# A change to a kernel

A Trainium2 kernel in raw Bass. Each change is traced through the code before it is run; then its result is given, and at the end why.

## The inputs

From the reference program:

~~~python
kernel_name = 'mk_adaln_d1_jaxref_r2_1c199f'
~~~

The reference program's inputs, by name, type and shape:

~~~text
L0_attn_x: float32 [1, 8192, 512]
L0_attn_Wq: float32 [1024, 512]
L0_attn_Wk: float32 [1024, 512]
L0_attn_Wv: float32 [1024, 512]
L0_attn_Wo: float32 [512, 1024]
L0_attn_Wg: float32 [1024, 512]
L0_attn_Wog: float32 [1024, 512]
L0_attn_Wd: float32 [16, 512]
L0_attn_bd: float32 [16]
L0_attn_norm_w: float32 [1024]
L0_ffn_W_r: float32 [512, 512]
L0_ffn_W_k: float32 [512, 512]
L0_ffn_W_v: float32 [512, 512]
L0_ffn_mu_r: float32 [512]
L0_ffn_mu_k: float32 [512]
L0_c: float32 [1, 512]
L0_wmod: float32 [512, 3072]
~~~

## The kernel

This version passes the check below. Parts that the changes do not touch are left out, as marked.

~~~python
from contextlib import ExitStack
import concourse.bass as bass
from concourse import mybir
F32 = mybir.dt.float32
F32R = mybir.dt.float32r
ALU = mybir.AluOpType
ACT = mybir.ActivationFunctionType
P = 128
DM = 512
HID = 1024
H = 16
DH = HID // H
TOK = 8192
CH = 128
NC = 2
T = NC * CH
NT = TOK // T
KD = DM // P
NP = HID // P
# ... lines 20 to 22 left out
def hold(eng, sem, value):
    if isinstance(value, int) and value <= 0:
        return
    eng.wait_ge(sem, value)
# ... lines 27 to 38 left out
def prepare(nc, t, jobs, name, norm=None, x_first=None, first=None):
    NS, NB = 4, 4
    is_mod = [len(job) == 2 for job in jobs]
    before = lambda flags, n: sum(flags[:n])
    banks_before = lambda n: 4 * (n - before(is_mod, n))
    with ExitStack() as ctx:
        stage = [ctx.enter_context(nc.sbuf_tensor(f"{name}_stage{n}", [P, 4, 512], F32)) for n in range(NS)]
        sums = ctx.enter_context(nc.sbuf_tensor(f"{name}_sums", [P, 2, 512], F32))
        bank = [ctx.enter_context(nc.psum_tensor(f"{name}_ps{n}", [P, 512], F32)) for n in range(NB)]
# ... lines 48 to 112 left out
        def _(pool):
            if first:
                pool.wait_ge(s["filled"], 1)
                one = t["ones"][:, :]
                nc.gpsimd.affine_select(out=t["ident"][:, :], in_=one, compare_op=ALU.is_equal, fill=0.0, base=0,
                                        pattern=[[-1, P]], channel_multiplier=1)
                nc.gpsimd.affine_select(out=t["upto"][:, :], in_=one, compare_op=ALU.is_ge, fill=0.0, base=0,
                                        pattern=[[1, P]], channel_multiplier=-1)
                nc.gpsimd.affine_select(out=t["after"][:, :], in_=one, compare_op=ALU.is_gt, fill=0.0, base=0,
                                        pattern=[[-1, P]], channel_multiplier=1).then_inc(s["masks"], 1)
# ... lines 123 to 143 left out
        def _(dve):
# ... lines 145 to 150 left out
                nc.vector.tensor_scalar(silu[:, 1, :], silu[:, 0, :], 1.0, None, ALU.add).then_inc(s["one"], 1)
# ... lines 152 to 163 left out
            for n, job in enumerate(jobs):
# ... lines 165 to 182 left out
                if is_mod[n]:
                    m = before(is_mod, n)
                    dve.wait_ge(loaded[n % NS], 16 * (n // NS + 1))
                    for k in range(KD):
                        rows, weight = stage[n % NS][:, k, :], t["silu_c"][:, k:k + 1]
# ... lines 188 to 191 left out
                        else:
                            dve.wait_ge(s["sum"], KD * m + k)
                            nc.vector.scalar_tensor_tensor(out=sums[:, m % 2, :], in0=rows, scalar=weight, in1=sums[:, m % 2, :],
                                                           op0=ALU.mult, op1=ALU.add).then_inc(s["sum"], 1)
# ... lines 196 to 224 left out
def weight_steps(nc, t, jobs, s, loaded, stage, scaled, bank):
    NS, NB = len(stage), len(bank)
# ... lines 227 to 235 left out
        earlier = [m for m in range(n) if scales[m]]
# ... lines 237 to 255 left out
    def round_hi(act, n):
        for k, (hi, _, col_scale) in enumerate(jobs[n][2]):
# ... lines 258 to 262 left out
            if col_scale is None:
                nc.scalar.copy(hi, src[:, :]).then_inc(s["hi"], 1)
            else:
                nc.scalar.activation(hi, src[:, :], ACT.Copy, scale=col_scale).then_inc(s["hi"], 1)
    def rest_lo(dve, n):
        for k, (hi, lo, col_scale) in enumerate(jobs[n][2]):
# ... lines 269 to 272 left out
            else:
                nc.vector.scalar_tensor_tensor(out=lo, in0=src[:, :], scalar=col_scale, in1=hi.bitcast(F32),
                                               op0=ALU.mult, op1=ALU.subtract).then_inc(s["lo"], 1)
# ... lines 276 to 278 left out
USES = [(kind, b) for b in range(4) for kind in KINDS] + [("v", b) for b in range(4)]
# ... lines 280 to 284 left out
def attention_pass(nc, t, W, norm, h_parts, next_jobs, stage, h_next, h_loaded, wmod_v, x_v, o_v, h_v, cum_v, cum_b):
    with ExitStack() as ctx:
        def sb(name, shape, dt=F32):
            return ctx.enter_context(nc.sbuf_tensor(name, shape, dt))
# ... lines 289 to 291 left out
        hT, h_hi, h_lo = h_parts
        q = sb("q", [P, NP, T])
# ... lines 294 to 306 stand in the diff
        gate = sb("gate", [P, 2, T])
# ... lines 308 to 330 stand in the diff
        grow = [ctx.enter_context(nc.semaphore(f"a_grow{n}")) for n in range(2)]
        w_bank = [psJ[0], psJ[1], *(psT[:, n:n + 2, :].rearrange("p k t -> p (k t)") for n in (0, 2))]
# ... lines 333 to 337 left out
        def evacuated(eng, i, u):
# ... lines 339 to 342 left out
            kind, b = USES[u]
            if kind == "k":
                hold(eng, s["k"], NP * i + b + 1)
            else:
                hold(eng, s["by_act"], NA * i + BY_ACT.index(USES[u]) + 1)
        def proj_done(i, use):
# ... lines 349 to 359 stand in the diff
                         cum_b[i, 1, 2 * p:2 * p + 2, :].unsqueeze(1).to_broadcast([2, DH, T])
                         ).then_inc(grow[p % 2], 16)
        m_buffer = [m_rows, cum_rows[:, :, :, :].rearrange("p a b t -> p a (b t)")]
# ... lines 363 to 366 left out
        def store_o(sp, j, p):
            sp.wait_ge(s["o"], NP * j + p + 1)
            sp.dma_start(o_v[j, :, p, :, :], o[:, p % 2, :, :]).then_inc(store[p % 2], 16)
        def sp_tile(sp, i, gla, proj, prep, opens=False):
            j = i - 1
            for p in range(NP):
# ... lines 373 to 378 left out
                if gla and p + 4 < NP:
                    spread_rows(sp, j, p + 4)
                if gla and p + 2 < NP:
                    grow_rows(sp, j, p + 2)
# ... lines 383 to 389 stand in the diff
                        grow_rows(sp, i, pair)
                if gla and (p > 0 or not opens):
# ... lines 392 to 399 left out
                if not proj and p == 7:
                    for part, h in enumerate(h_next):
# ... lines 402 to 408 stand in the diff
                        sp.dma_start(h_v[i, :, part, :, :], h[:, :, :].bitcast(F32)).then_inc(s["h_kept"], 16)
        @block.sync
        def _(sp):
# ... lines 412 to 421 left out
            sp_tile(sp, NT, True, False, 0)
            store_o(sp, NT - 1, NP - 1)
# ... lines 424 to 436 stand in the diff
                    wh, wl = (a[:, k, at:at + n] for a in W["v0" if b < 4 else "v1"])
                    last = three_passes(nc, bank[:, 0:n], hh, hl, wh, wl, k == 0, k == KD - 1)
                else:
                    wh, wl = (a[:, k, b * P:(b + 1) * P] for a in W[kind])
                    last = three_passes(nc, bank[:, 0:T], wh, wl, h_hi[:, k, :], h_lo[:, k, :], k == 0, k == KD - 1)
                if k == 0 and turns_decay:
                    nc.tensor.transpose(psN, w_new[:, 0:2, :].rearrange("p a b -> p (a b)"),
                                        t["ident"][:, :]).then_inc(s["n_turned"], 1)
            last.then_inc(s["proj"], 1)
        def turn_x(pe, n):
            pe.wait_ge(s["xn"], NC * (n + 1))
            hold(pe, s["hT"], KD * n)
            hold(pe, s["w_new"], n - 1)
            for k in range(KD):
                for c in range(NC):
# ... lines 452 to 475 stand in the diff
            hold(pe, s["m_out"], m)
            for b in range(KD):
                last = nc.tensor.matmul(psM[:, b:b + 1], m_sums[:, b * P:(b + 1) * P], t["ones"][:, 0:1],
                                        start=True, stop=True)
            last.then_inc(s["m_read"], 1)
        def pe_tile(pe, i, gla, proj, prep, opens=False):
            j = i - 1
            for p in range(NP):
# ... lines 484 to 488 left out
                if gla:
                    pe.wait_ge(s["k"], n + 1)
                    hold(pe, s["prob"], n)
                    for c in range(NC):
                        last = nc.tensor.transpose(psX[:, c, :], kg[:, p, c * CH:(c + 1) * CH], t["ident"][:, :])
                    last.then_inc(s["kT"], 1)
# ... lines 495 to 533 stand in the diff
                if not proj and p >= 2:
                    turn_w(pe, p - 2)
                if p == 0 and gla:
                    project(j, "v", 5, pe)
                if p > 0 and proj:
                    project(i, "q", p - 1, pe)
                    if p == 6:
                        pe.wait_ge(s["w_new"], i + 1)
# ... lines 542 to 551 left out
        def _(pe):
# ... lines 553 to 555 left out
            with pe.Fori(2, NT - 2) as i:
                pe_tile(pe, i, True, True, 2)
            pe_tile(pe, NT - 2, True, True, 1)
# ... lines 559 to 565 stand in the diff
            for k in range(KD):
                act.wait_ge(s["xT"], KD * n + 2 * (k // 2) + 2)
                nc.scalar.activation(hT[:, k, :], psT[:, k, :], ACT.Identity, bias=t["mod"][:, SA, k:k + 1],
                                     scale=t["ca1"][:, k:k + 1]).then_inc(s["hT"], 1)
        def round_h(act, i):
# ... lines 571 to 573 left out
            for k in range(KD):
                nc.scalar.copy(h_hi[:, k, :], hT[:, k, :]).then_inc(s["h_hi"], 1)
        def copy_v(act, i, b):
# ... lines 577 to 586 left out
            last.then_inc(s["by_act"], 1)
        def copy_g(act, i, b):
            act.wait_ge(s["proj"], proj_done(i, ("g", b)))
            hold(act, s["k"], NP * i + b - 1)
            nc.scalar.activation(gate[:, b % 2, :], psJ[USES.index(("g", b)) % 2][:, 0:T], ACT.Tanh,
                                 scale=0.5).then_inc(s["by_act"], 1)
        def softplus(act, i):
            act.wait_ge(s["softin"], i + 1)
            nc.scalar.activation(zt[:, 0, :, :], zt[:, 2, :, :], ACT.Exp).then_inc(s["e1"], 1)
            act.wait_ge(s["e1"], i + 1)
            nc.scalar.activation(zt[:, 2, :, :], zt[:, 0, :, :], ACT.Ln, bias=1.0).then_inc(s["l"], 1)
        def copy_q(act, i, b):
            act.wait_ge(s["proj"], proj_done(i, ("q", b)))
            hold(act, s["score"], NP * (i - 1) + b + 1)
            hold(act, s["qg"], NP * (i - 1) + b + 1)
            nc.scalar.copy(q[:, b, :], psJ[USES.index(("q", b)) % 2][:, 0:T]).then_inc(s["by_act"], 1)
        def turn_decay(act, i):
# ... lines 604 to 610 stand in the diff
            hold(act, s["state"], n + 1 - NP)
            hold(act, s["gla"], n - 1)
            nc.scalar.copy(held[:, p % 2, :], state[:, p, :]).then_inc(s["held"], 1)
# ... lines 614 to 620 stand in the diff
                n = NP * j + p
                if gla:
                    act.wait_ge(s["mask"], n + 1)
                    hold(act, s["gla"], n - 1)
                    if p == 0:
# ... lines 626 to 632 stand in the diff
                    if p == 6 and proj:
                        turn_decay(act, i)
                    if p == 1:
# ... lines 636 to 663 left out
        def _(act):
            affine_h(act, 0)
            act.wait_ge(s["zero"], 1)
# ... lines 667 to 675 left out
        def norm_stats(dve, n):
# ... lines 677 to 686 left out
            nc.vector.tensor_scalar(var_eps[:, :], mv[:, :, 1], LN_EPS, None, ALU.add).then_inc(s["var_eps"], 1)
        def norm_x(dve, n):
            dve.wait_ge(s["rstd"], n + 1)
            for c in range(NC):
                nc.vector.tensor_scalar(x[:, c, :], x[:, c, :], mv[:, c, 0:1], rstd[:, c:c + 1], ALU.subtract,
                                        ALU.mult).then_inc(s["xn"], 1)
# ... lines 693 to 696 left out
        def gate_k(dve, i, b):
            dve.wait_ge(s["by_act"], act_done(i, ("g", b)))
            dve.wait_ge(s["proj"], proj_done(i, ("k", b)))
            hold(dve, s["score"], NP * (i - 1) + b + 1)
            nc.vector.scalar_tensor_tensor(out=kg[:, b, :], in0=gate[:, b % 2, :], scalar=1.0,
                                           in1=psJ[USES.index(("k", b)) % 2][:, 0:T], op0=ALU.add,
                                           op1=ALU.mult).then_inc(s["k"], 1)
        def grow_q(dve, j, p):
            n = NP * j + p
# ... lines 706 to 713 stand in the diff
            for k in range(KD):
                rows, weight = m_buffer[m % 2][:, k, :], t["silu_c"][:, k:k + 1]
                if k == 0:
                    nc.vector.tensor_scalar(m_sums[:, :], rows, weight, None, ALU.mult).then_inc(s["m_sum"], 1)
                else:
                    dve.wait_ge(s["m_sum"], KD * m + k)
                    nc.vector.scalar_tensor_tensor(out=m_sums[:, :], in0=rows, scalar=weight, in1=m_sums[:, :],
                                                   op0=ALU.mult, op1=ALU.add).then_inc(s["m_sum"], 1)
        def keep_mod(dve, m):
            v, g = MODS[m], t["mod"][:, MODS[m], :]
            dve.wait_ge(s["m_read"], m + 1)
            nc.vector.tensor_copy(g, psM).then_inc(s["m_out"], 1)
            dve.wait_ge(s["m_out"], m + 1)
            if v == CB:
                nc.vector.tensor_scalar(t["cb1"][:, :], g, 1.0, None, ALU.add)
            if v in (GA, GB):
                nc.vector.tensor_scalar(sign[:, 0, :], g, 0.0, 2.0, ALU.is_ge, ALU.mult)
                nc.vector.scalar_tensor_tensor(out=sign[:, 1, :], in0=g, scalar=-1.0, in1=g, op0=ALU.mult,
                                               op1=ALU.max).then_inc(s["gate"], 1)
                dve.wait_ge(s["gate"], 3 * m + 1)
                nc.vector.tensor_scalar(sign[:, 2, :], sign[:, 1, :], 0.25, None, ALU.max)
                nc.vector.tensor_scalar(sign[:, 3, :], sign[:, 0, :], -1.0, None, ALU.add).then_inc(s["gate"], 1)
                dve.wait_ge(s["gate"], 3 * m + 2)
# ... lines 737 to 742 stand in the diff
                n = NP * j + p
                if not gla and p - 1 in MOD_STEPS:
                    keep_mod(dve, MOD_STEPS.index(p - 1))
                if not gla and p in MOD_STEPS:
                    weigh_mod(dve, MOD_STEPS.index(p))
                if p == 5 and proj:
                    dve.wait_ge(s["by_act"], act_done(i, ("v", 3)))
                    nc.vector.tensor_tensor(zt[:, 1, :, :], zt[:, 0, :, :],
                                            t["bd"][:, :].unsqueeze(1).to_broadcast([P, NC, H]),
                                            ALU.add).then_inc(s["zb"], 1)
                    dve.wait_ge(s["zb"], i + 1)
                    nc.vector.scalar_tensor_tensor(out=zt[:, 2, :, :], in0=zt[:, 1, :, :], scalar=-1.0,
                                                   in1=zt[:, 1, :, :], op0=ALU.mult, op1=ALU.min).then_inc(s["softin"], 1)
                if gla:
                    if p == 0:
                        dve.wait_ge(s["cur"], i)
                    dve.wait_ge(s["kT"], n + 1)
                    hold(dve, s["inc"], n)
                    nc.vector.tensor_tensor(
                        kw[:, :, :].rearrange("p c (h d) -> p c h d", h=2),
                        psX.rearrange("p c (h d) -> p c h d", h=2),
                        w_cur[:, 2, :, 2 * p:2 * p + 2].unsqueeze(3).to_broadcast([P, NC, 2, DH]),
                        ALU.mult).then_inc(s["kw"], 1)
                    grow_q(dve, j, p)
                    if not proj and p >= 3:
# ... lines 768 to 781 stand in the diff
                if p == 5 and proj:
                    dve.wait_ge(s["l"], i + 1)
# ... lines 784 to 794 stand in the diff
                    norm_x(dve, i + 1)
                if p == 4 and prep > 1:
                    norm_stats(dve, i + 2)
                if p == 5 and prep > 1:
# ... lines 799 to 801 left out
            if proj:
                dve.wait_ge(s["w_new"], i + 1)
# ... lines 804 to 815 stand in the diff
            dve_tile(dve, 1, True, True, 2, True)
            with dve.Fori(2, NT - 2) as i:
                dve_tile(dve, i, True, True, 2)
            dve_tile(dve, NT - 2, True, True, 1)
            dve_tile(dve, NT - 1, True, True, 0)
# ... lines 821 to 841 stand in the diff
                    rsqrt(pool, i + 1)
                if p == 4 and prep > 1:
# ... lines 844 to 857 stand in the diff
            return ctx.enter_context(nc.sbuf_tensor(name, shape, dt))
        def ps(name, shape):
# ... lines 860 to 886 left out
        psT = ps("psT2", [P, KD, T])
# ... lines 888 to 890 left out
        psK = psW + psG
        s = signals(nc, ctx, "b", "xb ol og sg sq sum4 sum2 sum1 ss ve3 rstd3 z zh zl wo x1 "
                 "st2 mv2 ve2 rstd2 xn2 xT2 h2 prev mixr xr_hi xr prevk mixk xk_hi xk last rr rs kt relu k2 ka_hi ka "
                 "kv fin1 fin keep store zero")
        s["hl"] = h_loaded
        block = ctx.enter_context(nc.Block())
        def load_h(sp, i):
            for part, h in enumerate((h_hi, h_lo)):
# ... lines 899 to 908 stand in the diff
                hold(sp, s["keep"], i)
                sp.dma_start(x1[:, :, :], x_v[i]).then_inc(s["xb"], 16)
            if prep:
# ... lines 912 to 936 left out
        def rows_product(bank, a_hi, a_lo, w, c, half, blocks, ready=()):
            for k in range(blocks):
                for at, eng, sem, value in ready:
# ... lines 940 to 949 left out
        def pe_tile(pe, i, att, ffn, prep, behind=False):
# ... lines 951 to 968 left out
            if att:
# ... lines 970 to 972 left out
                    last = nc.tensor.matmul(psR[0][:, c:c + 1], sq[:, 0, c * CH:(c + 1) * CH], t["ones"][:, 0:1],
                                            start=True, stop=True)
                last.then_inc(s["ss"], 1)
                hold(pe, s["relu"], KD * j)
                for c in range(NC):
                    ready = [(2 * n, pe, s["zl"], 4 * i + n + 1) for n in range(4)]
                    rows_product(psW[c], z_hi, z_lo, W["o"], c, 0, NP, ready if c == 0 else ()).then_inc(s["wo"], 1)
# ... lines 980 to 986 left out
            if ffn:
# ... lines 988 to 997 left out
                for c in range(NC):
                    ready = [(k, pe, s["ka"], KD * j + k + 1) for k in range(KD)]
                    rows_product(psR[c], ra_hi, ra_lo, W["v2"], c, 0, KD, ready if c == 0 else ()).then_inc(s["kv"], 1)
# ... lines 1001 to 1092 left out
        def dve_tile(dve, i, att, ffn, prep):
            j = i - 1
            if att:
                dve.wait_ge(s["sq"], 2 * (i + 1))
                for n in range(4):
                    cols = o[:, 2 * n:2 * n + 2, :]
                    dve.wait_ge(s["sg"], 4 * i + n + 1)
                    nc.vector.tensor_tensor(cols, cols, og[:, n % 2, :, :], ALU.mult).then_inc(s["z"], 1)
# ... lines 1101 to 1104 left out
                nc.vector.tensor_scalar(var_eps[:, 1, :], psR[0][:, 0:NC], 1.0 / HID, RMS_EPS, ALU.mult,
                                        ALU.add).then_inc(s["ve3"], 1)
            if ffn:
# ... lines 1108 to 1114 left out
                nc.vector.tensor_copy(h2[:, :, 0:1], h2[:, :, T:T + 1]).then_inc(s["last"], 1)
            if att:
                dve.wait_ge(s["rstd3"], i + 1)
                dve.wait_ge(s["xb"], 16 * (i + 1))
                for c in range(NC):
                    dve.wait_ge(s["wo"], NC * i + c + 1)
                    nc.vector.scalar_tensor_tensor(out=x1[:, c, :], in0=psW[c][:, :], scalar=rstd[:, 1, c:c + 1],
                                                   in1=x1[:, c, :], op0=ALU.mult, op1=ALU.add).then_inc(s["x1"], 1)
# ... lines 1123 to 1134 left out
            if ffn:
                for c in range(NC):
                    dve.wait_ge(s["kv"], NC * j + c + 1)
                    nc.vector.tensor_tensor(r[:, c, :], psR[c][:, :], r[:, c, :], ALU.mult).then_inc(s["fin1"], 1)
                    dve.wait_ge(s["fin1"], NC * j + c + 1)
                    nc.vector.tensor_tensor(r[:, c, :], x1_old[:, c, :], r[:, c, :], ALU.add).then_inc(s["fin"], 1)
# ... lines 1141 to 1144 left out
        def _(dve):
            nc.vector.memset(h2[:, :, 0:1], 0.0).then_inc(s["zero"], 1)
            dve.wait_ge(s["zero"], 1)
# ... lines 1148 to 1154 left out
        def rsqrt(pool, which, n, ready, done):
            pool.wait_ge(ready, n + 1)
            nc.gpsimd.tensor_tensor(rstd[:, which, :], var_eps[:, which, :], t["minus_half"][:, 0:NC],
                                    ALU.pow).then_inc(done, 1)
        def pool_tile(pool, i, att, ffn, prep):
            if att:
                pool.wait_ge(s["sq"], 2 * (i + 1))
                nc.gpsimd.tensor_tensor(sq[:, 0:4, :], sq[:, 0:4, :], sq[:, 4:8, :], ALU.add).then_inc(s["sum4"], 1)
                pool.wait_ge(s["sum4"], i + 1)
                nc.gpsimd.tensor_tensor(sq[:, 0:2, :], sq[:, 0:2, :], sq[:, 2:4, :], ALU.add).then_inc(s["sum2"], 1)
                pool.wait_ge(s["sum2"], i + 1)
                nc.gpsimd.tensor_tensor(sq[:, 0, :], sq[:, 0, :], sq[:, 1, :], ALU.add).then_inc(s["sum1"], 1)
                rsqrt(pool, 1, i, s["ve3"], s["rstd3"])
                rsqrt(pool, 0, i, s["ve2"], s["rstd2"])
        @block.gpsimd
        def _(pool):
            pool_tile(pool, 0, True, False, True)
            pool_tile(pool, 1, True, True, True)
            with pool.Fori(2, NT - 1) as i:
                pool_tile(pool, i, True, True, True)
            pool_tile(pool, NT - 1, True, True, False)
def adaln_gla_block(nc, x, wq, wk, wv, wo, wg, wog, wd, bd, norm_w, w_r, w_k, w_v, mu_r, mu_k, c, wmod, out):
# ... lines 1177 to 1185 stand in the diff
    with ExitStack() as ctx:
        t = {}
        for name, shape, dt in (
            ("ones", [P, P], F32), ("ident", [P, P], F32), ("upto", [P, P], F32), ("after", [P, P], F32),
# ... lines 1190 to 1201 left out
        def rows(w, n):
            return w.rearrange("(n r p) d -> n p r d", r=4, p=P)[n]
        with ExitStack() as first:
            W = {name: pair(first, name, KD, HID) for name in "qgk"}
# ... lines 1206 to 1213 left out
            for name, w in (("q", wq), ("g", wg), ("k", wk), ("v", wv)):
                for n in range(2):
                    half = t["half"][:, 0:1] if name == "k" else None
                    into, at = (W[f"v{n}"], 0) if name == "v" else (W[name], n * 512)
# ... lines 1218 to 1222 left out
        with ExitStack() as second:
# ... lines 1224 to 1239 left out
            with ExitStack() as between:
                stage = [between.enter_context(nc.sbuf_tensor(f"w_stage{n}", [P, 4, 512], F32)) for n in range(3)]
# ... lines 1242 to 1262 left out
~~~

## The check

Each version is built for the chip and then run in the instruction-level simulator with its race detector on. The run must end, and the outputs must be finite and agree with the reference within bounds. A version can fail by a data race, a semaphore race, a deadlock, NaN or inf, wrong values, a read of memory that it has not written, or a refusal by the build. The simulator fills memory that was never written with NaN and refuses most reads of bytes that still belong to an earlier tile.

## Change 1, to the kernel above

~~~diff
--- before.py
+++ after.py
@@ -294,13 +294,13 @@
         kg = sb("kg", [P, NP, T])
         v = sb("v", [P, NC, HID])
         o = sb("o", [P, 2, NC, CH])
-        prob = sb("prob", [P, 2, 4, CH])
+        prob = sb("prob", [P, 2, 4, DH])
         g_raw = sb("g_raw", [P, NC * H])
         sb("q_filler", [P, 16])
         cum_rows = sb("cum_rows", [P, 4, 4, CH])
         state = sb("state", [P, NP, DH])
         held = sb("held", [P, 2, DH])
-        mid = sb("mid", [P, 2, DH])
+        mid = sb("mid", [P, 2, 3, DH])
         kw = sb("kw", [P, NC, P])
         qg = sb("qg", [P, 2, T])
         grown = sb("grown", [P, 2, T])
@@ -308,23 +308,27 @@
         stats, mv, var_eps, rstd = (norm[part][:, 0] for part in ("stats", "mv", "var_eps", "rstd"))
         zt = sb("zt", [P, 3, NC, H])
         cum_out = sb("cum_out", [2 * NC * H, CH])
-        w_new = sb("w_new", [P, 4, NC * H])
+        w_new = sb("w_new", [P, 5, NC * H])
         w_cur = sb("w_cur", [P, 3, NC, H])
-        w_all = sb("w_all", [P, NC, NP])
+        w_all = sb("w_all", [P, NC, 2, NP])
+        g_half = sb("g_half", [P, 2, NC * H])
+        later = sb("later", [P, DH])
         tick = sb("tick", [P, 2])
         m_rows = sb("m_rows", [P, KD, 512])
         m_sums = sb("m_sums", [P, 512])
         sign = sb("sign", [P, 4, KD])
         psB = ps("psB", [P, 2, 4, CH])
-        psS, psX, psK = psB[:, :, 0:2, :], psB[:, 0, 2:4, :], psB[:, 1, 2:4, 0:DH]
+        psS, psX = psB[:, :, 0, :], psB[:, 0, 2:4, :]
+        psK = psB[:, :, 1, :].rearrange("p b (c d) -> p b c d", c=NC)
         psP = ps("psP", [P, 2, 4, CH])
         psO, psN = psP[:, :, 0, :], psP[0:2 * NC * H, 0, 1, :]
         psJ = [ps(f"psJ{n}", [P, 512]) for n in range(2)]
         psT = ps("psT", [P, KD, T])
-        psC = psT[:, 1, NC * H:4 * NC * H]
+        psH = psP[:, :, 3, :]
+        psC = psT[:, 1, NC * H:5 * NC * H]
         psM = psP[:, 1, 2, 0:KD]
         s = signals(nc, ctx, "a", "xT hT h_hi h_lo h_kept zb softin e1 l soft g_raw cum w_new n_turned n_out n_rows "
-                 "m_sum m_read m_out gate cur proj by_act k e mask score prob kT kw inc mid state held qg gla o zero")
+                 "m_sum m_read m_out gate cur proj by_act k e mask score prob kT kw inc mid state held qg gla o_part o zero")
         s.update(norm["s"])
         store = [ctx.enter_context(nc.semaphore(f"a_store{n}")) for n in range(2)]
         spread = [ctx.enter_context(nc.semaphore(f"a_spread{n}")) for n in range(4)]
@@ -349,11 +353,14 @@
             return NU * i + USES.index(use) + 1
         def act_done(i, use):
             return NA * i + BY_ACT.index(use) + 1
+        def rows_of(p):
+            return cum_rows[:, p % 4, 0:2, :]
         def spread_rows(sp, i, p):
             hold(sp, s["e"], NP * i + p - 3)
-            sp.dma_start(cum_rows[:, p % 4, :, :].rearrange("p (h c) t -> p h (c t)", h=2),
-                         cum_b[i, 0, 2 * p:2 * p + 2, :].unsqueeze(0).to_broadcast([P, 2, T])
-                         ).then_inc(spread[p % 4], 16)
+            for b in range(2):
+                sp.dma_start(rows_of(p)[b * DH:(b + 1) * DH, :, :],
+                             cum_b[i, 0, 2 * p:2 * p + 2, b * CH:(b + 1) * CH].unsqueeze(0).to_broadcast([DH, 2, CH])
+                             ).then_inc(spread[p % 4], 16)
         def grow_rows(sp, i, p):
             hold(sp, s["qg"], NP * i + p - 1)
             sp.dma_start(grown[:, p % 2, :],
@@ -383,7 +390,7 @@
                 if p == 7 and not gla:
                     sp.wait_ge(s["m_sum"], KD * len(MODS))
                 if p == 7 and proj:
-                    sp.wait_ge(s["n_rows"], 16 * (i + 1))
+                    sp.wait_ge(s["n_rows"], 32 * (i + 1))
                     for pair in range(4):
                         spread_rows(sp, i, pair)
                     for pair in range(2):
@@ -402,7 +409,8 @@
                         sp.dma_start(h[:, :, :].bitcast(F32), h_v[0, :, part, :, :]).then_inc(h_loaded, 16)
                 if p == 6 and proj:
                     sp.wait_ge(s["n_out"], i + 1)
-                    sp.dma_start(cum_v[i], cum_out[:, :]).then_inc(s["n_rows"], 16)
+                    for b in range(2):
+                        sp.dma_start(cum_v[i, :, b, :, :], cum_out[:, b * DH:(b + 1) * DH]).then_inc(s["n_rows"], 16)
                 if p == 0 and proj:
                     sp.wait_ge(s["h_lo"], KD * (i + 1))
                     for part, h in enumerate((h_hi, h_lo)):
@@ -424,13 +432,15 @@
             for n in range(2):
                 sp.wait_ge(store[n], 16 * NP // 2 * NT)
             sp.wait_ge(s["h_kept"], 32 * NT)
-        def project(i, kind, b, pe, turns_decay=False):
+        def project(i, kind, b, pe, turns_decay=False, ready=None):
             u = USES.index((kind, b))
             bank = psJ[u % 2]
             evacuated(pe, i, u - 2)
             for k in range(KD):
                 if u == 0:
                     pe.wait_ge(s["h_lo"], KD * i + k + 1)
+                if ready and k == KD - 1:
+                    ready()
                 if kind == "v":
                     c, at, n = (b // 2, b % 2 * VZ, VZ) if b < 4 else (b - 4, 0, 512)
                     hh, hl = (a[:, k, c * CH:(c + 1) * CH] for a in (h_hi, h_lo))
@@ -452,24 +462,35 @@
                     last = nc.tensor.transpose(psT[:, k, c * CH:(c + 1) * CH], x[:, c, k * P:(k + 1) * P],
                                                t["ident"][:, :])
                 last.then_inc(s["xT"], 1)
-        def weigh_v(pe, n, p):
+        def o_ready(pe, n):
             pe.wait_ge(s["prob"], n + 1)
-            pe.wait_ge(s["mid"], n + 1)
+            pe.wait_ge(s["mid"], 3 * (n + 1))
             pe.wait_ge(s["held"], n + 1)
             pe.wait_ge(s["qg"], n + 1)
             hold(pe, s["o"], n)
-            for c in range(NC):
-                for h in range(2):
-                    side = (h + c) % 2
-                    nc.tensor.matmul(psO[side * DH:(side + 1) * DH, h, :], v[:, c, p * P + h * DH:p * P + (h + 1) * DH],
-                                     prob[:, p % 2, 2 * h + c, :], start=True, stop=False, tile_position=(0, side * DH))
+        def kv_ready(pe, j, p):
+            n = NP * j + p
+            pe.wait_ge(s["kw"], n + 1)
+            hold(pe, s["state"], n)
+            pe.wait_ge(s["by_act"], act_done(j, ("q", p)))
+            pe.wait_ge(s["by_act"], act_done(j, ("v", 5 if p > 3 else 3)))
+        def weigh_v(pe, p):
+            for h in range(2):
+                for b in range(2):
+                    for c in range(NC):
+                        nc.tensor.matmul(psO[c * DH:(c + 1) * DH, b, h * DH:(h + 1) * DH],
+                                         v[b * DH:(b + 1) * DH, c, p * P + h * DH:p * P + (h + 1) * DH],
+                                         prob[b * DH:(b + 1) * DH, p % 2, 2 * h + c, :], start=True, stop=True,
+                                         tile_position=(b * DH, c * DH))
         def add_held(pe, p):
-            for c, s_in in enumerate((held, mid)):
-                for h in range(2):
-                    r, side = slice(h * DH, (h + 1) * DH), (h + c) % 2
-                    last = nc.tensor.matmul(psO[side * DH:(side + 1) * DH, h, :], s_in[r, p % 2, :],
-                                            qg[r, p % 2, c * CH:(c + 1) * CH], start=False, stop=True,
-                                            tile_position=(h * DH, side * DH))
+            for b in range(2):
+                for c in range(NC):
+                    for h in range(2):
+                        r = slice(h * DH, (h + 1) * DH)
+                        s_in = mid[r, p % 2, 2 * c + b - 1, :] if c or b else held[r, p % 2, :]
+                        last = nc.tensor.matmul(psH[c * DH:(c + 1) * DH, h, b * DH:(b + 1) * DH], s_in,
+                                                qg[r, p % 2, c * CH + b * DH:c * CH + (b + 1) * DH], start=True, stop=True,
+                                                tile_position=(h * DH, c * DH))
             last.then_inc(s["gla"], 1)
         def finish_mod(pe, m):
             pe.wait_ge(s["m_sum"], KD * (m + 1))
@@ -495,39 +516,45 @@
                 if p == 6 and proj:
                     pe.wait_ge(s["g_raw"], i + 1)
                     pe.wait_ge(s["hT"], KD * (i + 2 if prep else i + 1))
-                    for n3, m in enumerate(("upto", "after", "ones")):
-                        last = nc.tensor.matmul(psC[:, n3 * NC * H:(n3 + 1) * NC * H], t[m][:, :], g_raw[:, :],
-                                                start=True, stop=True)
+                    for n3, m in enumerate(("upto", "after")):
+                        nc.tensor.matmul(psC[:, n3 * NC * H:(n3 + 1) * NC * H], t[m][:, :], g_raw[:, :],
+                                         start=True, stop=True)
+                    last = nc.tensor.matmul(psC[:, 2 * NC * H:4 * NC * H], t["ones"][:, :],
+                                            g_half[:, :, :].rearrange("p b n -> p (b n)"), start=True, stop=True)
                     last.then_inc(s["cum"], 1)
-                if p == 0 and gla:
-                    project(j, "v", 4, pe)
-                if p > 0 and proj:
-                    project(i, "g", p - 1, pe)
-                if gla:
-                    if p > 0 or not opens:
+                follows = p > 0 or not opens
+                def ready():
+                    if follows:
                         if p == 7 and proj:
                             pe.wait_ge(s["n_out"], i + 1)
-                        weigh_v(pe, n - 1, (p - 1) % NP)
-                    pe.wait_ge(s["kw"], n + 1)
-                    hold(pe, s["state"], n)
-                    pe.wait_ge(s["by_act"], act_done(j, ("q", p)))
-                    pe.wait_ge(s["by_act"], act_done(j, ("v", 5 if p > 3 else 3)))
+                        o_ready(pe, n - 1)
+                    kv_ready(pe, j, p)
+                if p == 0 and gla:
+                    project(j, "v", 4, pe, ready=ready)
+                elif proj and p > 0:
+                    project(i, "g", p - 1, pe, ready=ready if gla else None)
+                elif gla:
+                    ready()
+                if gla:
+                    if follows:
+                        weigh_v(pe, (p - 1) % NP)
                     for c in range(NC):
-                        for h in range(2):
-                            r = slice(h * DH, (h + 1) * DH)
-                            last = nc.tensor.matmul(psK[r, c, :], kw[:, c, r],
-                                                    v[:, c, p * P + h * DH:p * P + (h + 1) * DH],
-                                                    start=True, stop=True, tile_position=(0, h * DH))
+                        for b in range(2):
+                            for h in range(2):
+                                r, rows = slice(h * DH, (h + 1) * DH), slice(b * DH, (b + 1) * DH)
+                                last = nc.tensor.matmul(psK[r, b, c, :], kw[rows, c, r],
+                                                        v[rows, c, p * P + h * DH:p * P + (h + 1) * DH],
+                                                        start=True, stop=True, tile_position=(b * DH, h * DH))
                     last.then_inc(s["inc"], 1)
                     for c in range(NC):
                         for b in range(2):
                             for h in range(2):
                                 r, rows = slice(h * DH, (h + 1) * DH), slice(b * DH, (b + 1) * DH)
-                                last = nc.tensor.matmul(psS[rows, h, c, :], kg[r, p, c * CH + b * DH:c * CH + (b + 1) * DH],
-                                                        q[r, p, c * CH:(c + 1) * CH], start=True, stop=True,
-                                                        tile_position=(h * DH, b * DH))
+                                at = slice(c * CH + b * DH, c * CH + (b + 1) * DH)
+                                last = nc.tensor.matmul(psS[rows, h, c * DH:(c + 1) * DH], kg[r, p, at], q[r, p, at],
+                                                        start=True, stop=True, tile_position=(h * DH, b * DH))
                     last.then_inc(s["score"], 1)
-                    if p > 0 or not opens:
+                    if follows:
                         add_held(pe, (p - 1) % NP)
                 if not proj and p == 2:
                     pe.wait_ge(s["by_act"], NA * NT)
@@ -559,7 +586,8 @@
             pe_tile(pe, NT - 1, True, True, 0)
             pe_tile(pe, NT, True, False, 0)
             turn_w(pe, NW - 1)
-            weigh_v(pe, NP * NT - 1, NP - 1)
+            o_ready(pe, NP * NT - 1)
+            weigh_v(pe, NP - 1)
             add_held(pe, NP - 1)
         def affine_h(act, n):
             hold(act, s["h_lo"], KD * n)
@@ -604,7 +632,7 @@
             act.wait_ge(s["cum"], i + 1)
             hold(act, s["cur"], i)
             nc.scalar.activation(w_new[:, 0, :], psC[:, 0:NC * H], ACT.Copy, scale=-1.0)
-            nc.scalar.activation(w_new[:, 1:4, :], psC.rearrange("p (a b) -> p a b", a=3),
+            nc.scalar.activation(w_new[:, 1:5, :], psC.rearrange("p (a b) -> p a b", a=4),
                                  ACT.Exp).then_inc(s["w_new"], 1)
         def keep_state(act, j, p):
             n = NP * j + p
@@ -614,7 +642,7 @@
         def copy_o(act, n, p, j):
             act.wait_ge(s["gla"], n + 1)
             hold(act, store[p % 2], 16 * (NP // 2 * j + p // 2))
-            nc.scalar.copy(o[:, p % 2, :, :], psO[:, :, :]).then_inc(s["o"], 1)
+            nc.scalar.copy(o[:, p % 2, :, :], psH).then_inc(s["o_part"], 1)
         def act_tile(act, i, gla, proj, prep, opens=False):
             j = i - 1
             for p in range(NP):
@@ -626,7 +654,7 @@
                         act.wait_ge(s["cur"], i)
                     for c in range(NC):
                         for h in range(2):
-                            last = nc.scalar.activation(prob[:, p % 2, 2 * h + c, :], cum_rows[:, p % 4, 2 * h + c, :], ACT.Exp,
+                            last = nc.scalar.activation(prob[:, p % 2, 2 * h + c, :], rows_of(p)[:, h, c * DH:(c + 1) * DH], ACT.Exp,
                                                         bias=w_cur[:, 0, c, 2 * p + h:2 * p + h + 1], scale=-1.0)
                     last.then_inc(s["e"], 1)
                     keep_state(act, j, p)
@@ -706,8 +734,9 @@
             dve.wait_ge(s["by_act"], act_done(j, ("q", p)))
             dve.wait_ge(grow[p % 2], 16 * (NP // 2 * j + p // 2 + 1))
             hold(dve, s["gla"], n - 1)
-            nc.vector.tensor_tensor(qg[:, p % 2, :], q[:, p, :], grown[:, p % 2, :],
-                                    ALU.mult).then_inc(s["qg"], 1)
+            nc.vector.tensor_tensor(qg[:, p % 2, :].rearrange("p (c b t) -> p c b t", b=2, c=NC),
+                                    q[:, p, :].rearrange("p (c b t) -> p c b t", b=2, c=NC), grown[:, p % 2, :].rearrange(
+                "p (b c t) -> p c b t", b=2, c=NC), ALU.mult).then_inc(s["qg"], 1)
         def weigh_mod(dve, m):
             dve.wait_ge(m_loaded[m % 2], 16 * (m // 2 + 1))
             hold(dve, s["m_read"], m)
@@ -737,6 +766,11 @@
                 nc.vector.tensor_tensor(t["ga" if v == GA else "gb"][:, :], sign[:, 2, :], sign[:, 3, :],
                                         ALU.mult).then_inc(s["gate"], 1)
                 dve.wait_ge(s["gate"], 3 * m + 3)
+        def sum_o(dve, n, p):
+            dve.wait_ge(s["o_part"], n + 1)
+            nc.vector.tensor_tensor(o[:, p % 2, :, :].rearrange("p h (b t) -> p h b t", b=2),
+                                    o[:, p % 2, :, :].rearrange("p h (b t) -> p h b t", b=2),
+                                    psO.rearrange("p b (h t) -> p h b t", h=2), ALU.add).then_inc(s["o"], 1)
         def dve_tile(dve, i, gla, proj, prep, opens=False):
             j = i - 1
             for p in range(NP):
@@ -768,14 +802,19 @@
                         rest_w(dve, p - 3)
                     dve.wait_ge(s["score"], n + 1)
                     dve.wait_ge(s["held"], n + 1)
-                    nc.vector.scalar_tensor_tensor(out=mid[:, p % 2, :], in0=state[:, p, :], scalar=w_all[:, 0, p:p + 1],
-                                                   in1=psK[:, 0, :], op0=ALU.mult, op1=ALU.add).then_inc(s["mid"], 1)
-                    dve.wait_ge(s["mid"], n + 1)
-                    nc.vector.scalar_tensor_tensor(out=state[:, p, :], in0=mid[:, p % 2, :], scalar=w_all[:, 1, p:p + 1],
-                                                   in1=psK[:, 1, :], op0=ALU.mult, op1=ALU.add).then_inc(s["state"], 1)
+                    for m in range(4):
+                        c, b = m // 2, m % 2
+                        if m:
+                            dve.wait_ge(s["mid"], 3 * n + m)
+                        into, done = (mid[:, p % 2, m, :], s["mid"]) if m < 3 else (state[:, p, :], s["state"])
+                        nc.vector.scalar_tensor_tensor(out=into, in0=mid[:, p % 2, m - 1, :] if m else state[:, p, :],
+                                                       scalar=w_all[:, c, b, p:p + 1], in1=psK[:, b, c, :], op0=ALU.mult,
+                                                       op1=ALU.add).then_inc(done, 1)
                     dve.wait_ge(s["e"], n + 1)
-                    nc.vector.tensor_tensor(prob[:, p % 2, :, :].rearrange("p (h c) t -> p h c t", h=2),
-                                            prob[:, p % 2, :, :].rearrange("p (h c) t -> p h c t", h=2), psS, ALU.mult).then_inc(s["prob"], 1)
+                    pr = prob[:, p % 2, :, :].rearrange("p (h c) t -> p h (c t)", h=2)
+                    nc.vector.tensor_tensor(pr, pr, psS, ALU.mult).then_inc(s["prob"], 1)
+                if gla and (p > 0 or not opens):
+                    sum_o(dve, n - 1, (p - 1) % NP)
                 if p == 0 and proj:
                     for k in range(KD):
                         rest_h(dve, i, k)
@@ -784,11 +823,15 @@
                     nc.vector.scalar_tensor_tensor(out=zt[:, 0, :, :], in0=zt[:, 1, :, :], scalar=0.0, in1=zt[:, 2, :, :],
                                                    op0=ALU.max, op1=ALU.add).then_inc(s["soft"], 1)
                     dve.wait_ge(s["soft"], i + 1)
+                    for b in range(2):
+                        rows = slice(b * DH, (b + 1) * DH)
+                        nc.vector.tensor_scalar(g_half[rows, b, :].rearrange("p (h c) -> p c h", c=NC), zt[rows, 0, :, :],
+                                                -1.0, None, ALU.mult)
                     nc.vector.tensor_scalar(g_raw[:, :].rearrange("p (h c) -> p c h", c=NC), zt[:, 0, :, :], -1.0, None,
                                             ALU.mult).then_inc(s["g_raw"], 1)
                 if p == 6 and proj:
                     dve.wait_ge(s["n_turned"], i + 1)
-                    hold(dve, s["n_rows"], 16 * i)
+                    hold(dve, s["n_rows"], 32 * i)
                     nc.vector.tensor_copy(cum_out[:, :], psN).then_inc(s["n_out"], 1)
                 if p == 0 and not gla:
                     norm_stats(dve, i + 1)
@@ -804,12 +847,18 @@
                 hold(dve, s["state"], NP * i)
                 for h in range(2):
                     r = slice(h * DH, (h + 1) * DH)
-                    nc.vector.tensor_copy(w_all[r, :, :],
-                                          w_new[r, 3, :].rearrange("p (b h c) -> p h c b", c=NC, h=2)[:, h, :, :])
+                    nc.vector.tensor_copy(w_all[r, :, :, :],
+                                          w_new[r, 3:5, :].rearrange("p b (g h c) -> p h c b g", c=NC, h=2)[:, h, :, :, :])
                 nc.vector.tensor_copy(w_cur[:, :, :, :], w_new[:, 0:3, :].rearrange("p a (h c) -> p a c h", c=NC)).then_inc(s["cur"], 1)
                 gate_k(dve, i, NP - 1)
         @block.vector
         def _(dve):
+            nc.vector.memset(g_half[:, :, :], 0.0)
+            nc.vector.memset(t["upto"][0:DH, DH:P], 0.0)
+            nc.vector.memset(t["after"][DH:P, 0:DH], 0.0)
+            for b in range(2):
+                rows = slice(b * DH, (b + 1) * DH)
+                nc.vector.tensor_scalar(later[rows, :], t["upto"][rows, rows], -1.0, -1.0e30, ALU.add, ALU.mult)
             nc.vector.memset(state[:, :, :], 0.0).then_inc(s["zero"], 1)
             dve.wait_ge(s["zero"], 1)
             dve_tile(dve, 0, False, True, 2)
@@ -821,21 +870,22 @@
             dve_tile(dve, NT, True, False, 0)
             for n in (NW - 2, NW - 1):
                 rest_w(dve, n)
+            sum_o(dve, NP * NT - 1, NP - 1)
         def rsqrt(pool, n):
             pool.wait_ge(s["var_eps"], n + 1)
             nc.gpsimd.tensor_tensor(rstd[:, :], var_eps[:, :], t["minus_half"][:, 0:NC], ALU.pow).then_inc(s["rstd"], 1)
-        def mask_rows(pool, i, p, fill):
-            pool.wait_ge(spread[p % 4], 16 * (NP // 4 * i + p // 4 + 1))
+        def mask_rows(pool, i, p):
+            pool.wait_ge(spread[p % 4], 32 * (NP // 4 * i + p // 4 + 1))
             hold(pool, s["mask"], NP * i + p)
             nc.gpsimd.tensor_tensor(tick[:, 1:2], t["zeros"][:, :], t["zeros"][:, :], ALU.mult)
-            nc.gpsimd.affine_select(out=cum_rows[:, p % 4, :, :], in_=cum_rows[:, p % 4, :, :], compare_op=ALU.is_ge,
-                                    fill=fill, base=0, pattern=[[0, 4], [1, CH]],
-                                    channel_multiplier=-1).then_inc(s["mask"], 1)
-        def pool_tile(pool, i, gla, proj, prep, fill):
+            rows = rows_of(p).rearrange("p h (c t) -> p h c t", c=NC)
+            nc.gpsimd.tensor_tensor(rows, rows, later[:, :].unsqueeze(1).unsqueeze(1).to_broadcast([P, 2, NC, DH]),
+                                    ALU.add).then_inc(s["mask"], 1)
+        def pool_tile(pool, i, gla, proj, prep):
             j = i - 1
             for p in range(NP):
                 if gla:
-                    mask_rows(pool, j, p, fill)
+                    mask_rows(pool, j, p)
                 if not proj and 1 <= p <= NW and next_jobs[p - 1][1] is not None:
                     scale_w(pool, p - 1)
                 if p == 0 and not gla:
@@ -844,14 +894,14 @@
                     rsqrt(pool, i + 2)
         @block.gpsimd
         def _(pool):
-            far = pool.to_reg(1.0e30)
-            pool_tile(pool, 0, False, True, 2, far)
-            pool_tile(pool, 1, True, True, 2, far)
+            pool.wait_ge(s["zero"], 1)
+            pool_tile(pool, 0, False, True, 2)
+            pool_tile(pool, 1, True, True, 2)
             with pool.Fori(2, NT - 2) as i:
-                pool_tile(pool, i, True, True, 2, far)
-            pool_tile(pool, NT - 2, True, True, 1, far)
-            pool_tile(pool, NT - 1, True, True, 0, far)
-            pool_tile(pool, NT, True, False, 0, far)
+                pool_tile(pool, i, True, True, 2)
+            pool_tile(pool, NT - 2, True, True, 1)
+            pool_tile(pool, NT - 1, True, True, 0)
+            pool_tile(pool, NT, True, False, 0)
 def output_pass(nc, t, W, h_next, h_loaded, x_v, o_v, h_v, out_v):
     with ExitStack() as ctx:
         def sb(name, shape, dt=F32):
@@ -899,10 +949,9 @@
                 sp.dma_start(h[:, :, :].bitcast(F32), h_v[i, :, part, :, :]).then_inc(s["hl"], 16)
         def load_o(sp, i):
             for h in range(2):
-                for side in range(2):
-                    c = (h + side) % 2
+                for c in range(NC):
                     sp.dma_start(o[h * DH:(h + 1) * DH, :, c * CH:(c + 1) * CH],
-                                 o_v[i, side * DH:(side + 1) * DH, :, h, :]).then_inc(s["ol"], 16)
+                                 o_v[i, c * DH:(c + 1) * DH, :, h, :]).then_inc(s["ol"], 16)
         def sp_tile(sp, i, att, ffn, prep):
             j = i - 1
             if att:
@@ -1177,9 +1226,9 @@
     o_dram = nc.dram_tensor("o_dram", (NT, P, NP, T), F32).ap()
     x_v = x.rearrange("a (i c p) d -> (a i) p c d", c=NC, p=CH)
     out_v = out.rearrange("a (i c p) d -> (a i) p c d", c=NC, p=CH)
-    cum_dram = nc.dram_tensor("cum_dram", (NT, 2 * NC * H, CH), F32).ap()
-    cum_v = cum_dram
-    cum_b = cum_dram.rearrange("i (a h c) t -> i a h (c t)", a=2, c=NC)
+    cum_dram = nc.dram_tensor("cum_dram", (NT, 2 * H, T), F32).ap()
+    cum_v = cum_dram.rearrange("i (a c) (b d t) -> i a b c d t", c=1, b=2, d=NC)
+    cum_b = cum_dram.rearrange("i (a h) t -> i a h t", a=2)
     h_dram = nc.dram_tensor("h_dram", (NT, P, 2, KD * T), F32).ap()
     h_v = h_dram.rearrange("i p a (k t) -> i p a k t", k=KD)
     o_v = o_dram.rearrange("i p b (c t) -> i p b c t", c=NC)
~~~

### Trace

1. Hunks in order.
 - Buffers: `prob` becomes [P,2,4,64], `mid` [P,2,3,64], `w_new` 5 rows and `w_all` [P,NC,2,NP]. `g_half` and `later` are new.
 - PSUM: `psK` spans both psB banks, `psH` is psP slot 3, and `psC` has 128 columns. `o_part` is a new semaphore.
 - SP: two spread DMAs and two cum stores per use, so their counts become 32.
 - PE: waits move into `ready`, and matmuls become 64-row blocks.
 - ACT: 4 decay rows; `copy_o` reads psH.
 - DVE: permuted `grow_q`, four state steps, `sum_o`, `g_half`, `w_all`, initial memsets.
 - Pool: an add of `later` replaces affine_select.
 - DRAM: `cum_dram` is re-laid out and `load_o` re-indexed.

2. Space. `prob` -2048 bytes, `mid` +1024, `w_new` +128, `w_all` +64, `g_half` +256, `later` +256: net -320 bytes. PSUM stays at psB 2 + psP 2 + psJ 2 + psT 2 = 8 banks. psC is psT columns 288..415, inside bank 0.

3. Masks. `upto[k,m]` is 1 for m>=k, and zeroing `[0:64, 64:128]` restarts the cumulative sum at token 64. `after[k,m]` is 1 for k>m, and zeroing `[64:128, 0:64]` stops it at the half. `later` reads only diagonal blocks, disjoint from both memsets, so no same-engine read-after-write arises. Its value is (1-1)·-1e30 = 0 when allowed, and (0-1)·-1e30 = +1e30 when query < key. `scale=-1.0` in the exp turns that into 0. Pool waits for `zero` 1, attached to a later DVE instruction in a FIFO queue. PE first reads upto after `g_raw` 1, later still.

4. `g_half`. It is memset, then rewritten only after `dve.wait_ge(s["zero"], 1)`. Block b is nonzero only on rows of half b, so ones·g_half gives both half totals. Can DVE overwrite it while PE reads? The end of each tile has `dve.wait_ge(s["w_new"], i + 1)`, and w_new follows `cum`. Closed. `g_raw` is incremented by the instruction after the g_half writes.

5. w_new 0..4 are -cum, exp cum, exp after, exp total b0, exp total b1. The `w_all` view "p b (g h c) -> p h c b g" at [:,h] is [64,2,2,8], equal to its target; `w_all[:, c, b, p]` reads the exp of the right total.

6. DRAM layout. psN rows are a·32+head·2+c. Store b sends `cum_out[:, b*64:...]`, 64x64, to [32,1,2,64] in order (a head), c, t: flattened orders agree. Does the shape mismatch matter? `grow_rows` already sends [2,64,256] into [128,256], so mismatched shapes with equal counts can build. Each stored row is ordered (b c t). Spread takes columns b·128.. as (c t) onto partitions of half b, as the exp reads them. `grown` is viewed "p (b c t) -> p c b t", against q as (c b t): indices align, with three free dims like the existing kw operation.

7. DMA counts. n_rows: SP waits for 32(i+1), DVE holds 32i. Spread: two DMAs of 16 per use, Pool waits for 32·(use+1), a full total. Reuse of a slot waits for `e` of four pairs earlier, which follows its mask. No partial count is taken for completion.

8. Row tiles and banks. Two row tiles must not write one bank at once, the Trainium skill's PSUM page says. weigh_v has row tile b into psO bank b; add_held row tile h into psH bank h; psK row tile b into bank b; psS row tile h into bank h. In each, tile index equals bank. Every matmul has start=True into its own columns with nothing accumulated, so clearing bits does no harm.

9. psB between engines. `hold(pe, s["prob"], n)` precedes the kT transposes, and prob is DVE's last psB read of a pair. DVE's psX read ends at kw n+1, awaited before psK. DVE waits for `score` n+1 before mid, state and prob. Closed.

10. psP between engines. weigh_v for n-1 follows `hold(pe, s["o"], n)`, called with n-1, so sum_o of n-2 is done. ACT reads psH after gla; DVE reads psO after `o_part`, so they never overlap. DVE's psN copy comes after sum_o in its queue, and PE at p=7 waits for n_out. Could the psN transpose at p=6 meet copy_o or sum_o of pair 5? The lines after the w_new wait are left out; the older copy_o read the same two banks there. If they wait on `o`, that increment now comes after both reads. No printed line decides it.

11. State algebra. For m=0..2, mid m is the state after block 2c+b; add_held for (c,b) uses mid[2c+b-1], or held for (0,0). mid counts: pair 0 waits 1, 2, 3; pair n waits 3n+m; PE waits for 3(n+1). Reuse of mid and qg at n follows `hold(dve, s["gla"], n - 1)`, the release of n-2.

12. Output. psH is [c·64+d, h, (b t)] and psO [c·64+d, b, (h t)], permuted in sum_o to h b t. Only one input is PSUM. `load_o` takes rows c·64 and slot h into rows h·64, chunk c: matching. o[p%2] is rewritten after its store, which waited on `o` from sum_o.

13. Deadlock through `ready`. At p=0, v4 ends only after kw of this pair; kT was issued before, DVE needs cur i from the previous tile, and by_act (q,0) and (v,3) precede v4. At p=3, project g 2 waits for kw n+1, needing DVE to finish tick p=2, including sum_o(n-2), which needs gla n-1 from PE's tick 2. Done. At tick n, DVE's sum_o(n-1) needs copy_o after gla n, and PE reaches that with no further DVE result. Might ACT wait, before copy_o, on DVE work placed after sum_o? The visible head (mask, e, held, turn_decay) does not; the call's place is left out.
 - At p=6, turn_decay needs cum, issued by PE at the tick's start from g_raw of tick 5. Fine.
 - Tile 1 pair 0 skips o_ready, weigh_v and sum_o alike; the tail adds o_ready, weigh_v, add_held and sum_o for the last pair.

14. Weighing. No fault appears in layout, counts, tiles or values. The riskiest new access is sum_o's read of psO beside ACT's psH read and PE's next writes, closed by `dve.wait_ge(s["o_part"], n + 1)` and `hold(pe, s["o"], n)`. The remaining doubt is the unseen position of copy_o and of the psN wait. A pass is expected.

Verdict before the run: it passes the check (chance of passing: 82 in 100).

### Result

The version passed the check. It also gave the right result on a Trainium2 chip.

## Why change 1 passed

A near version failed with a data race:

~~~text
PsumBankConflict: PSUM bank conflict (core 0): PE WRITE(psP) and the earlier PE WRITE(psP) both use PSUM bank 3, partitions 0-31, and nothing orders them: the earlier instruction is PE instruction #588 and engine PE is only synchronized with PE instructions through #565. PSUM collision: two Tensor Engine matmuls from different row tiles (stationary operands at SBUF partitions 64 and 0, tiling mode 64x64) write the same PSUM bank quadrant (partitions 0-63 and 0-63) without ordering. The PE array runs different row tiles of one tiling mode concurrently; on trn2 this is NRT error 1004 (PSUM_COLLISION) at 4 or more fp32 columns per matmul and silently wrong sums at 1-2 columns.
[cut]
~~~

From that version to this one (the hunks that bear on the fault; 3 others are left out):

~~~diff
--- before.py
+++ after.py
@@ -325,8 +325,9 @@
         psJ = [ps(f"psJ{n}", [P, 512]) for n in range(2)]
         psT = ps("psT", [P, KD, T])
+        psH = psP[:, :, 3, :]
         psC = psT[:, 1, NC * H:5 * NC * H]
         psM = psP[:, 1, 2, 0:KD]
         s = signals(nc, ctx, "a", "xT hT h_hi h_lo h_kept zb softin e1 l soft g_raw cum w_new n_turned n_out n_rows "
-                 "m_sum m_read m_out gate cur proj by_act k e mask score prob kT kw inc mid state held qg gla o zero")
+                 "m_sum m_read m_out gate cur proj by_act k e mask score prob kT kw inc mid state held qg gla o_part o zero")
         s.update(norm["s"])
         store = [ctx.enter_context(nc.semaphore(f"a_store{n}")) for n in range(2)]
@@ -480,15 +481,16 @@
                         nc.tensor.matmul(psO[c * DH:(c + 1) * DH, b, h * DH:(h + 1) * DH],
                                          v[b * DH:(b + 1) * DH, c, p * P + h * DH:p * P + (h + 1) * DH],
-                                         prob[b * DH:(b + 1) * DH, p % 2, 2 * h + c, :], start=h == 0, stop=False,
+                                         prob[b * DH:(b + 1) * DH, p % 2, 2 * h + c, :], start=True, stop=True,
                                          tile_position=(b * DH, c * DH))
-        def add_held(pe, p, cross):
-            for h in range(2):
-                b, r = (h + cross) % 2, slice(h * DH, (h + 1) * DH)
+        def add_held(pe, p):
+            for b in range(2):
                 for c in range(NC):
-                    s_in = mid[r, p % 2, 2 * c + b - 1, :] if c or b else held[r, p % 2, :]
-                    last = nc.tensor.matmul(psO[c * DH:(c + 1) * DH, b, r], s_in,
-                                            qg[r, p % 2, c * CH + b * DH:c * CH + (b + 1) * DH], start=False, stop=cross == 1,
-                                            tile_position=(h * DH, c * DH))
-            return last
+                    for h in range(2):
+                        r = slice(h * DH, (h + 1) * DH)
+                        s_in = mid[r, p % 2, 2 * c + b - 1, :] if c or b else held[r, p % 2, :]
+                        last = nc.tensor.matmul(psH[c * DH:(c + 1) * DH, h, b * DH:(b + 1) * DH], s_in,
+                                                qg[r, p % 2, c * CH + b * DH:c * CH + (b + 1) * DH], start=True, stop=True,
+                                                tile_position=(h * DH, c * DH))
+            last.then_inc(s["gla"], 1)
         def finish_mod(pe, m):
             pe.wait_ge(s["m_sum"], KD * (m + 1))
@@ -537,5 +539,4 @@
                     if follows:
                         weigh_v(pe, (p - 1) % NP)
-                        add_held(pe, (p - 1) % NP, 0)
                     for c in range(NC):
                         for b in range(2):
@@ -555,5 +556,5 @@
                     last.then_inc(s["score"], 1)
                     if follows:
-                        add_held(pe, (p - 1) % NP, 1).then_inc(s["gla"], 1)
+                        add_held(pe, (p - 1) % NP)
                 if not proj and p == 2:
                     pe.wait_ge(s["by_act"], NA * NT)
@@ -643,6 +643,5 @@
             act.wait_ge(s["gla"], n + 1)
             hold(act, store[p % 2], 16 * (NP // 2 * j + p // 2))
-            nc.scalar.copy(o[:, p % 2, :, :].rearrange("p h (b t) -> p b h t", b=2),
-                           psO.rearrange("p b (h t) -> p b h t", h=2)).then_inc(s["o"], 1)
+            nc.scalar.copy(o[:, p % 2, :, :], psH).then_inc(s["o_part"], 1)
         def act_tile(act, i, gla, proj, prep, opens=False):
             j = i - 1
@@ -768,4 +767,9 @@
                                         ALU.mult).then_inc(s["gate"], 1)
                 dve.wait_ge(s["gate"], 3 * m + 3)
+        def sum_o(dve, n, p):
+            dve.wait_ge(s["o_part"], n + 1)
+            nc.vector.tensor_tensor(o[:, p % 2, :, :].rearrange("p h (b t) -> p h b t", b=2),
+                                    o[:, p % 2, :, :].rearrange("p h (b t) -> p h b t", b=2),
+                                    psO.rearrange("p b (h t) -> p h b t", h=2), ALU.add).then_inc(s["o"], 1)
         def dve_tile(dve, i, gla, proj, prep, opens=False):
             j = i - 1
~~~

`psO` and `psH` are two slots of the same two `psP` banks, so with no wait or explicit drain between them both sets of matmuls must keep each row tile in its own bank. `weigh_v` puts row tile `b * DH` into bank b of `psO`. `add_held` reads `held`, `mid` and `qg` on rows `h * DH` and writes `psH[c * DH:(c + 1) * DH, h, b * DH:(b + 1) * DH]`, so row tile h goes to bank h.

The near version accumulated into `psO[c * DH:(c + 1) * DH, b, r]` with `b = (h + cross) % 2`. With cross 0 the bank equalled h. With cross 1, row tile 0 wrote bank 1 and row tile 64 wrote bank 0. Those banks also take the opposite row tile from `weigh_v` and the cross 0 call.

The message reports this: two PE writes of `psP` in bank 3, stationary operands at partitions 64 and 0, unordered. The message does not name the source lines, but of the printed 64x64 matmuls into `psP` only those of the cross 1 `add_held` call put a row tile into the other tile's bank, so one of the two writes is one of them. The rule is in the message and on the PSUM page: different row tiles may not write one bank quadrant at once.

The price of separate slots is a sum of two halves. `copy_o` moves `psH` to `o`, then `sum_o` adds `psO` after `dve.wait_ge(s["o_part"], n + 1)`. PE reuses both only after `hold(pe, s["o"], n)`.

The trace in hindsight. The forecast was right. Step 8 decided it: "tile index equals bank" holds for `weigh_v`, `add_held`, `psK` and `psS`, and it is exactly what the near version broke. Step 14 ranked `sum_o` as the riskiest access, while the near run shows the bank index in `add_held` to be a proven one.

The space total of -320 bytes, `psC` at columns 288 to 415, the 8 banks and the waits of 32 and 3n+m all recount.

Steps 10 and 13 left open the `psN` transpose against the reads of pair 5, and the place of the `copy_o` call, both on left-out lines. The pass shows no race or deadlock there in the simulator; the chip run gave the right result. Step 6's assumption that these mismatched DMA shapes build is settled as well.

To carry over. When a matmul is split into row tiles, tabulate for every matmul the start partition of its stationary operand against its PSUM bank, including other slots of the same bank, and check that unordered matmuls from different row tiles of one tiling mode never share a bank quadrant.
